# A change to a kernel

A Trainium2 kernel in Tile for eight cores. Each change is traced through the code before it is run; then its result is given, and at the end why.

## The inputs

From the reference program:

~~~python
kernel_name = 'mk_macaron_d1_jaxref_r4_a2a419'
~~~

The reference program's inputs, by name, type and shape, before any split over the cores:

~~~text
L0_attn_x: bfloat16 [4, 2048, 256]
L0_attn_Wq: bfloat16 [256, 256]
L0_attn_bq: bfloat16 [256]
L0_attn_Wk: bfloat16 [256, 256]
L0_attn_bk: bfloat16 [256]
L0_attn_Wv: bfloat16 [256, 256]
L0_attn_bv: bfloat16 [256]
L0_attn_Wo: bfloat16 [256, 256]
L0_attn_bo: bfloat16 [256]
L0_ffn_router_w: bfloat16 [256, 8]
L0_ffn_w1: bfloat16 [256, 1024]
L0_ffn_b1: bfloat16 [1024]
L0_ffn_w2: bfloat16 [1024, 256]
L0_ffn_b2: bfloat16 [256]
~~~

## The kernel

This version passes the check below. Parts that the changes do not touch are left out, as marked.

~~~python
import numpy as np
import ml_dtypes
import concourse.bass as bass
import concourse.tile as tile
from concourse import mybir
from concourse.libnrt import PhysicalAddress, logical_to_physical_core_id
from concourse.kernels.custom_comms.operand import get_peer_info
ACT = mybir.ActivationFunctionType
ALU = mybir.AluOpType
AX = mybir.AxisListType
F32 = mybir.dt.float32
BF = mybir.dt.bfloat16
ET = mybir.EngineType
P = 128
D = 256
NH = 16
NT = 8
CT = 4
CW = CT * P
NF = 8
BLOCKS = ((0, 2), (2, 2), (4, 1), (5, 1), (6, 1), (7, 1))
SCALE = 0.25
EPS = 1e-5
GC0 = 0.7978845608028654
GC1 = 0.044715
HOLD = 1.001
PE_COLS = 1550
ACT_COLS = 400
SHIFT = 20.0
TINY = 1e-36
SUM_MIN = 1e-30
SUM_MAX = 1e33
def input_shard_spec():
    return {"L0_attn_x": (("core_a", "core_b"), "hbm", None)}
def _constants():
    half = 8
    inv = 1.0 / 10000.0 ** (np.arange(half, dtype=np.float32) / half)
    ang = np.outer(np.arange(2048, dtype=np.float32), inv)
    ang = np.concatenate([ang, ang], axis=-1)
    cs = np.concatenate([np.cos(ang), np.sin(ang)], axis=-1).astype(np.float32)
    table = np.zeros((8, 4, 32, 1024), np.float32)
    for r in range(8):
        own = cs[(r % 2) * 1024 : (r % 2 + 1) * 1024]
        own = own.reshape(P, NT, 32).transpose(2, 1, 0).reshape(32, 1024)
        table[r] = own
    ident = np.eye(P, dtype=np.float32).astype(ml_dtypes.bfloat16)
    fold = np.zeros((P, P), np.float32)
    for p in range(P):
        for m in range(P):
            if p // 32 == m // 32 and p % 16 == m % 16:
                fold[p, m] = 1.0
    fold = fold.astype(ml_dtypes.bfloat16)
    sel = np.zeros((P, 68), np.float32)
    for j in range(4):
        for d in range(16):
            sel[32 * j + d, 16 * j + d] = 1.0
        sel[32 * j + 16, 64 + j] = 1.0
    spread = np.zeros((P, 3, P), np.float32)
    for m in range(P):
        spread[32 * (m // 32) + 16, 0, m] = 1.0
        if m % 32 < 16:
            for b in range(2):
                spread[64 * b + 16 * (m // 32) + m % 32, 1 + b, m] = 1.0
    spread = spread.reshape(P, 3 * P).astype(ml_dtypes.bfloat16)
    return table.reshape(1024, 1024), np.concatenate([ident, fold, sel.astype(ml_dtypes.bfloat16)], axis=1), spread
def _route(arm, dst_rank):
    rank = arm.logical % 8
    base = arm.logical - rank
    phys = logical_to_physical_core_id(base + dst_rank, arm.pa.node_id)
    info = get_peer_info(arm.pa, PhysicalAddress.from_phys(phys, node_id=arm.pa.node_id))
    return info.peer_pid, info.peer_routing_id, info.peer_dma_mask
def kernel(tc, ins, outs):
    nc = tc.nc
    table_np, mats_np, spread_np = _constants()
    d_table = nc.inline_tensor(table_np, name="rope_table")
    d_spread = nc.inline_tensor(spread_np, name="spread_bf")
    d_mats = nc.inline_tensor(mats_np, name="mats_bf")
    pid = nc.sync.partition_id()
    x_in = ins["L0_attn_x"][0].rearrange("(p n) d -> p n d", n=NT)
    out_view = outs[0].rearrange("b (h p n) d -> (b h) p n d", h=2, n=NT)
    import contextlib
    with contextlib.ExitStack() as es:
        cp = es.enter_context(tc.sbuf_pool(name="const", bufs=1))
        wp = es.enter_context(tc.sbuf_pool(name="work", bufs=2))
        ptp = es.enter_context(tc.sbuf_pool(name="pt", bufs=4))
        ps_a = es.enter_context(tc.psum_pool(name="ps_a", bufs=1))
        ps_m = es.enter_context(tc.psum_pool(name="ps_m", bufs=1))
        def ctile(shape, dt, name):
            return cp.tile(shape, dt, name=name, tag=name)
        def pmisc(shape, dt, name):
            return ps_m.tile(shape, dt, name=name, tag="misc")
        def pacc(shape, dt, name):
            return ps_a.tile(shape, dt, name=name, tag="acc")
        def pbig(shape, dt, name):
            return ps_s[-1].tile(shape, dt, name=name, tag="s")
        ps_s = []
        xp = [ctile([P, CT, D], BF, f"x{c}") for c in range(2)]
        wraw = {k: ctile([P, 2, D], BF, f"raw{k}") for k in ("Wk", "Wq", "Wv", "Wo")}
        mats = ctile([P, 2 * P + 68], BF, "mats")
        ident, fold, sel = mats[:, 0:P], mats[:, P : 2 * P], mats[:, 2 * P :]
        w1 = ctile([P, 2, 1024], BF, "w1")
        w2 = ctile([P, NF, D], BF, "w2")
        b1r = ctile([NF, P], BF, "b1r")
        blk = ctile([NF, NF, P], BF, "blk")
        rw = ctile([P, 2, 8], BF, "rw")
        rope = ctile([P, 1024], F32, "rope")
        rows = ctile([1, 5, D], BF, "rows")
        def wview(k):
            return ins[k].rearrange("(c p) f -> p c f", p=P)
        nc.sync.dma_start(out=xp[0][:, 0:2, :], in_=x_in[:, 0:2, :])
        nc.scalar.dma_start(out=xp[0][:, 2:4, :], in_=x_in[:, 2:4, :])
        nc.sync.dma_start(out=mats[:], in_=d_mats[:, :])
        nc.scalar.dma_start(out=wraw["Wk"][:], in_=wview("L0_attn_Wk"))
        nc.sync.dma_start(out=wraw["Wq"][:], in_=wview("L0_attn_Wq"))
        nc.scalar.dma_start(out=w1[:], in_=wview("L0_ffn_w1"))
        nc.sync.dma_start(out=b1r[:], in_=ins["L0_ffn_b1"][:].rearrange("(t p) -> t p", p=P))
        nc.sync.dma_start(out=rw[:], in_=wview("L0_ffn_router_w"))
        nc.sync.dma_start(out=wraw["Wv"][:], in_=wview("L0_attn_Wv"))
        nc.sync.dma_start(out=wraw["Wo"][:], in_=wview("L0_attn_Wo"))
        nc.sync.dma_start(out=xp[1][:], in_=x_in[:, CT:, :])
        nc.sync.dma_start(out=w2[:], in_=wview("L0_ffn_w2"))
        nc.sync.dma_start(out=rope[:], in_=d_table[bass.ds(pid * P, P), :])
        spread = ctile([P, 3, P], BF, "spread")
        nc.sync.dma_start(out=spread[:], in_=d_spread[:, :].rearrange("p (k m) -> p k m", k=3))
        for i, k in enumerate(["L0_ffn_b2", "L0_attn_bq", "L0_attn_bk", "L0_attn_bv", "L0_attn_bo"]):
            nc.gpsimd.dma_start(out=rows[0:1, i, :], in_=ins[k][:].unsqueeze(0))
        warm = ctile([P, CW], BF, "warm")
        nc.vector.memset(warm[:], 0.0)
        ones = ctile([1, CW], BF, "ones")
        nc.vector.memset(ones[:], 1.0)
        nhalf = ctile([P, CT], F32, "nhalf")
        nc.gpsimd.memset(nhalf[:], -0.5)
        va = [ctile([P, CT, NH, 32], BF, f"va{c}") for c in range(4)]
        kT = [ctile([P, 4, CW], BF, f"kT{c}") for c in range(4)]
        qT = [ctile([P, 4, CW], BF, f"qT{c}") for c in range(2)]
        b1 = ctile([P, NF], F32, "b1")
        wT = {}
        bqk = {k: ctile([P, 4], F32, f"P{k}") for k in ("bq", "bk")}
        bvb = ctile([P, D], F32, "bvb")
        x1 = [ctile([P, CT, D], F32, f"x1_{c}") for c in range(2)]
        x2 = ctile([P, NT, D], F32, "x2")
        part = [ctile([P, CW], F32, f"part{g}") for g in range(4)]
        early = ctile([P, 16 * (NT - 1) + 3 * P], F32, "early")
        recs = early[:, : 16 * (NT - 1)].rearrange("p (g t j) -> p g t j", g=4, j=4)
        rect = ctile([P, 6], F32, "rect")
        recl = ctile([P, 4], BF, "recl")
        recb = ctile([P, P], F32, "recb")
        tiny = ctile([1, 4], BF, "tiny")
        nc.gpsimd.memset(tiny[:], TINY)
        woP = ctile([P, 4, D], BF, "woP")
        lim = ctile([P, 4], F32, "lim")
        onec = ctile([P, 1], F32, "onec")
        nc.gpsimd.memset(onec[:], 1.0)
        okc = ctile([1, 1], F32, "okc")
        oks = ctile([1, 8, 1], F32, "oks")
        bad = ctile([1, 1], mybir.dt.int32, "bad")
        euler = ctile([P, 1, 8], F32, "euler")
        nc.gpsimd.memset(euler[:], float(np.e))
        def ln_pair_stats(src, a, b, mv, st, tag, stats=True):
            r = wp.tile([P, 2], F32, name=f"rs{tag}{a}", tag="rs", bufs=6)
            for t in range(a, b) if stats else ():
                nc.vector.bn_stats(st[:, t, :], src[:, t, :])
            for t in range(a, b):
                nc.vector.bn_aggr(mv[:, t, :], st[:, t, :])
            (nc.vector if b - a == 1 else nc.gpsimd).tensor_scalar(r[:, : b - a], mv[:, a:b, 1], EPS, None, op0=ALU.add)
            nc.gpsimd.tensor_tensor(r[:, : b - a], r[:, : b - a], nhalf[:, : b - a], op=ALU.pow)
            return r
        def ln_pair_norm(src, dst, a, b, mv, r):
            for t in range(a, b):
                nc.vector.tensor_scalar(dst[:, t, :], src[:, t, :], mv[:, t, 0:1], r[:, t - a : t - a + 1],
                                  op0=ALU.subtract, op1=ALU.mult)
        def early_sums():
            nc.vector.tensor_reduce(rect[:, 4:5], early[:], axis=AX.X, op=ALU.min)
            nc.vector.tensor_reduce(rect[:, 5:6], early[:], axis=AX.X, op=ALU.max)
        def safe_sums():
            nc.vector.tensor_copy(rect[:, 0:4], recl[:])
            nc.vector.tensor_reduce(lim[:, 0:1], rect[:], axis=AX.X, op=ALU.min)
            nc.vector.tensor_reduce(lim[:, 1:2], rect[:], axis=AX.X, op=ALU.max)
            nc.vector.tensor_scalar(lim[:, 2:3], lim[:, 0:1], 1.0 / SUM_MAX, None, op0=ALU.is_ge)
            nc.vector.scalar_tensor_tensor(lim[:, 3:4], lim[:, 1:2], 1.0 / SUM_MIN, lim[:, 2:3],
                                           op0=ALU.is_le, op1=ALU.mult)
        def ln_gen(src, dst, n, tag, before=None, between=None):
            st = wp.tile([P, CT, 6], F32, name=f"st{tag}", tag="st")
            mv = wp.tile([P, CT, 2], F32, name=f"mv{tag}", tag="mv")
# ... lines 185 to 197 left out
        def layernorm(*args, **kw):
            run(ln_gen(*args, **kw))
        work = [0]
        def mm(out, lhsT, rhs, **kw):
            work[0] += rhs.free_size() * rhs.partition_size() // P
            nc.tensor.matmul(out, lhsT=lhsT, rhs=rhs, **kw)
        def tr(out, src, idn):
            work[0] += P
            nc.tensor.transpose(out, src, idn)
        def transpose_gen(src, n, tag, out, pool=None, copy=None):
            w = n * P
            dst = wp.tile([P, 2, w], BF, name=f"tT{tag}", tag=f"tT{n}")
            ps = (pool or pmisc)([P, 2, w], BF, f"tp{tag}")
            for t in range(n):
                if t == 2:
                    yield HOLD
                for c in range(2):
                    tr(ps[:, c, t * P : (t + 1) * P], src[:, t, c * P : (c + 1) * P], ident)
            (copy or nc.vector.tensor_copy)(dst[:], ps[:])
            out.append(dst)
            yield 99
        def transposed(*args, **kw):
            out = []
            run(transpose_gen(*args, out, **kw))
            return out[0]
        def router_mm(xnT, n, tag, lp):
            for t in range(n):
                for c in range(2):
                    mm(lp[:, t, :], lhsT=xnT[:, c, t * P : (t + 1) * P], rhs=rw[:, c, :],
                       start=(c == 0), stop=(c == 1))
            top = wp.tile([P, CT, 8], F32, name=f"rt{tag}", tag="rt")
            d = wp.tile([P, CT, 2], F32, name=f"rd{tag}", tag="rd")
            for t in range(n):
                nc.vector.max(top[:, t, :], lp[:, t, :])
            nc.vector.tensor_tensor(d[:, :n], top[:, :n, 0:2], top[:, :n, 0:1].to_broadcast([P, n, 2]), op=ALU.subtract)
            nc.gpsimd.tensor_tensor(d[:, :n], euler[:, :, 0:2].to_broadcast([P, n, 2]), d[:, :n], op=ALU.pow)
            return d
        def router_w(d, n, tag):
            z = wp.tile([P, CT, 1], F32, name=f"rz{tag}", tag="rz")
            w = wp.tile([P, CT, 1], F32, name=f"rw{tag}", tag="rwt", bufs=4)
            nc.vector.tensor_tensor(z[:, :n], d[:, :n, 0:1], d[:, :n, 1:2], op=ALU.add)
            nc.vector.reciprocal(z[:, :n], z[:, :n])
            nc.vector.scalar_tensor_tensor(d[:, :n], d[:, :n], 0.5, z[:, :n].to_broadcast([P, n, 2]),
                                           op0=ALU.mult, op1=ALU.mult)
            nc.vector.tensor_tensor(w[:, :n], d[:, :n, 0:1], d[:, :n, 1:2], op=ALU.add)
            return w
        def router_last(xnT, lp):
            top = wp.tile([P, 8], F32, name="toplast", tag="toplast", bufs=1)
            d = wp.tile([P, 4], F32, name="dlast", tag="dlast", bufs=1)
            for c in range(2):
                mm(lp[:, 0, :], lhsT=xnT[:, c, :], rhs=rw[:, c, :], start=(c == 0), stop=(c == 1))
            nc.vector.max(top[:], lp[:, 0, :])
            nc.vector.tensor_scalar(d[:, 0:2], top[:, 0:2], top[:, 0:1], None, op0=ALU.subtract)
            nc.gpsimd.tensor_tensor(d[:, 0:2], euler[:, 0, 0:2], d[:, 0:2], op=ALU.pow)
            return d
        def router_last_w(d):
            nc.vector.tensor_scalar(d[:, 2:3], d[:, 0:1], d[:, 1:2], 2.0, op0=ALU.add, op1=ALU.mult)
            nc.vector.reciprocal(d[:, 2:3], d[:, 2:3])
            nc.vector.tensor_scalar(d[:, 3:4], d[:, 1:2], d[:, 2:3], None, op0=ALU.mult)
            w = wp.tile([P, CT, 1], F32, name="wlast", tag="rwt", bufs=4)
            nc.vector.scalar_tensor_tensor(w[:, 0, :], d[:, 0:1], d[:, 2:3], d[:, 3:4], op0=ALU.mult, op1=ALU.add)
            return w
        def ffn2_mm(ps, hT, t):
            mm(ps, lhsT=ones[:, :P], rhs=rows[0:1, 0, :], start=True, stop=False)
            for f in range(NF):
                mm(ps, lhsT=hT[:, f, t * P : (t + 1) * P], rhs=w2[:, f, :], start=False, stop=(f == NF - 1))
                if f % 2 == 1 and f < NF - 1:
                    yield HOLD
        def run(gen):
            for _ in gen:
                pass
        def hidden_direct(xnT, tag, after):
            hT = wp.tile([P, NF, CW], BF, name=f"hT{tag}", tag="hT4", bufs=2)
            for f in range(NF):
                ps = pbig([P, CW], F32, f"hp{tag}{f}")
                for c in range(2):
                    nc.tensor.matmul(ps[:], lhsT=w1[:, c, f * P : (f + 1) * P], rhs=xnT[:, c, :],
                                     start=(c == 0), stop=(c == 1))
                nc.scalar.activation(hT[:, f, :], ps[:], ACT.Gelu_apprx_tanh, bias=b1[:, f : f + 1])
                after(f)
            return hT
        def hidden_last(xnT, tag):
            hT = wp.tile([P, NF, P], BF, name=f"hT{tag}", tag="hT1", bufs=1)
            for a in range(2):
                ps = hidden_bias[a]
                for f in range(4):
                    for c in range(2):
                        mm(ps[:, f, :], lhsT=w1[:, c, (4 * a + f) * P : (4 * a + f + 1) * P], rhs=xnT[:, c, :],
                           start=False, stop=(c == 1 and f == 3))
                nc.scalar.activation(hT[:, 4 * a : 4 * a + 4, :], ps[:], ACT.Gelu_apprx_tanh)
            return hT
# ... lines 289 to 291 left out
        def prep_hidden_bias():
            for a in range(2):
                ps = pbig([P, 4, P], F32, f"hplast{a}")
                mm(ps[:], lhsT=b1r[:], rhs=blk[:, 4 * a : 4 * a + 4, :], start=True, stop=False)
                hidden_bias.append(ps)
        def hidden_tanh(xnT, n, tag, out):
            w = n * P
            hT = wp.tile([P, NF, w], BF, name=f"hT{tag}", tag=f"hT{n}", bufs=2 if n == 4 else 1)
# ... lines 300 to 302 left out
            if npair == 1:
                for f0 in (0, k):
                    ps = pmisc([P, k, w], F32, f"hp{tag}{f0}")
                    for b in range(k):
                        if b == k // 2:
                            yield HOLD
                        for c in range(2):
                            mm(ps[:, b, :], lhsT=w1[:, c, (f0 + b) * P : (f0 + b + 1) * P], rhs=xnT[:, c, :],
                               start=(c == 0), stop=(c == 1))
                    nc.vector.tensor_tensor(hT[:, f0 : f0 + k, :], ps[:],
                                            b1[:, f0 : f0 + k].unsqueeze(2).to_broadcast([P, k, w]), op=ALU.add)
                    if f0 == 0:
                        yield 99
                v = wp.tile([P, s, w], BF, name=f"gv{tag}", tag="gv")
                nc.vector.tensor_tensor(v[:], hT[:], hT[:], op=ALU.mult)
                nc.vector.tensor_scalar(v[:], v[:], GC1, 1.0, op0=ALU.mult, op1=ALU.add)
                nc.vector.tensor_tensor(v[:], v[:], hT[:], op=ALU.mult)
                yield 299
                yield 99
                th = wp.tile([P, s, w], BF, name=f"gt{tag}", tag="gt")
                nc.scalar.activation(th[:], v[:], ACT.Tanh, scale=GC0)
                work[0] -= ACT_COLS
                yield 99
                nc.vector.tensor_scalar(th[:], th[:], 1.0, 0.5, op0=ALU.add, op1=ALU.mult)
                nc.vector.tensor_tensor(hT[:], th[:], hT[:], op=ALU.mult)
                yield 99
                out.append(hT)
                return
            vs, ths = {}, {}
            def span(p):
                return hT[:, p * s : (p + 1) * s, :]
            def square(p, a):
                if a == 0:
                    vs[p] = wp.tile([P, s, w], BF, name=f"gv{tag}{p}", tag="gv")
                h = hT[:, p * s + a * k : p * s + (a + 1) * k, :]
                nc.gpsimd.tensor_tensor(vs[p][:, a * k : (a + 1) * k, :], h, h, op=ALU.mult)
            def cubic(p):
                nc.vector.tensor_scalar(vs[p][:], vs[p][:], GC1, 1.0, op0=ALU.mult, op1=ALU.add)
                nc.vector.tensor_tensor(vs[p][:], vs[p][:], span(p), op=ALU.mult)
            def tanh(p):
                ths[p] = wp.tile([P, s, w], BF, name=f"gt{tag}{p}", tag="gt")
                nc.scalar.activation(ths[p][:], vs[p][:], ACT.Tanh, scale=GC0)
                work[0] -= ACT_COLS
            def finish(p):
                nc.vector.tensor_scalar(ths[p][:], ths[p][:], 1.0, 0.5, op0=ALU.add, op1=ALU.mult)
                nc.vector.tensor_tensor(span(p), ths[p][:], span(p), op=ALU.mult)
            for p in range(npair + 2):
                if p < npair:
                    for a in range(2):
# ... lines 352 to 354 left out
                        for i, (b, c) in enumerate(mms):
                            if i == len(mms) // 2:
                                yield HOLD
                            mm(ps[:, b, :], lhsT=w1[:, c, (f0 + b) * P : (f0 + b + 1) * P], rhs=xnT[:, c, :],
                               start=(c == 0), stop=(c == 1))
                        nc.vector.tensor_tensor(hT[:, f0 : f0 + k, :], ps[:],
# ... lines 361 to 380 left out
        def prep_weight(ps, k):
            for i in range(2):
                for o in range(2):
                    tr(ps[:, i, o * P : (o + 1) * P], wraw[k][:, o, i * P : (i + 1) * P], ident)
        def prep_qk(k):
            ps = pbig([P, 2, D], BF, f"wps{k}")
            prep_weight(ps, k)
            t = ctile([P, 2, NH, 32], BF, f"T{k}")
            v = ps[:].rearrange("p c (h d) -> p c h d", d=16)
            nc.scalar.copy(t[:, :, :, 0:16], v)
            nc.scalar.activation(t[:, :, :, 16:24], v[:, :, :, 8:16], ACT.Copy, scale=-1.0)
            nc.scalar.copy(t[:, :, :, 24:32], v[:, :, :, 0:8])
            wT[k] = t
        def prep_vo():
            ps = pbig([P, 2, 2, D], BF, "wpsvo")
            t = ctile([P, 2, 2, D], BF, "Tvo")
            for i, k in enumerate(("Wv", "Wo")):
                prep_weight(ps[:, i], k)
                wT[k] = t[:, i]
            nc.vector.tensor_copy(t[:], ps[:])
        def prep_bias_rows():
            for i, k in ((1, "bq"), (2, "bk")):
                t = ctile([1, NH, 32], BF, f"T{k}")
                v = rows[0:1, i, :].rearrange("p (h d) -> p h d", d=16)
                nc.gpsimd.tensor_copy(t[:, :, 0:16], v)
                nc.gpsimd.tensor_scalar(t[:, :, 16:24], v[:, :, 8:16], -1.0, None, op0=ALU.mult)
                nc.gpsimd.tensor_copy(t[:, :, 24:32], v[:, :, 0:8])
                wT[k] = t
        def prep_bias():
            ps = pacc([P, 8 + D], F32, "bps")
            for i, k in ((0, "bq"), (1, "bk")):
                for g in range(4):
                    mm(ps[:, 4 * i + g : 4 * i + g + 1], lhsT=wT[k][0:1, 4 * g : 4 * g + 4, :],
                                     rhs=ones[0:1, 0:1], start=True, stop=True)
            mm(ps[:, 8:], lhsT=ones[0:1, :P], rhs=rows[0:1, 3, :], start=True, stop=True)
            def evacuate():
                nc.vector.tensor_copy(bqk["bq"][:], ps[:, 0:4])
                nc.vector.tensor_copy(bqk["bk"][:], ps[:, 4:8])
                nc.vector.tensor_copy(bvb[:], ps[:, 8:])
            return evacuate
        def proj_mm(w, g, xnT, ps):
            for i in range(2):
                mm(ps[:], lhsT=wT[w][:, i, 4 * g : 4 * g + 4, :], rhs=xnT[:, i, :],
                                 start=(i == 0), stop=(i == 1))
                if i == 0:
                    yield HOLD
        def k_group(c, g, xnT, pool):
            ps = pool([P, CW], F32, f"pk{c}{g}")
            yield from proj_mm("Wk", g, xnT, ps)
            nc.vector.scalar_tensor_tensor(kT[c][:, g, :], ps[:], bqk["bk"][:, g : g + 1],
                                           rope[:, c * CW : (c + 1) * CW], op0=ALU.add, op1=ALU.mult)
            yield 199
        def q_group_a(c, g, xnT, pool, out):
            ps = pool([P, CW], F32, f"pq{c}{g}")
            yield from proj_mm("Wq", g, xnT, ps)
            r = wp.tile([P, CW], BF, name=f"rp{c}{g}", tag="rp")
            nc.vector.scalar_tensor_tensor(r[:], ps[:], bqk["bq"][:, g : g + 1],
                                           rope[:, c * CW : (c + 1) * CW], op0=ALU.add, op1=ALU.mult)
            out.append(r)
        def q_group_b(c, g, r, pool, copy):
            ps = pool([P, CW], F32, f"pf{c}{g}")
            mm(ps[:], lhsT=fold, rhs=r[:], start=True, stop=True)
            copy(qT[c][:, g, :], ps[:])
        def q_group(c, g, xnT, pool):
            out = []
            yield from q_group_a(c, g, xnT, pool, out)
            yield 199
            q_group_b(c, g, out[0], pool, nc.vector.tensor_copy)
            yield 199
        def v_proj(c, xnT, pools):
            for t0, pool in ((0, pools[0]), (2, pools[1])):
                ps = pool([P, 2, D], F32, f"pv{c}{t0}")
                for b in range(2):
# ... lines 454 to 456 left out
                    for i in range(2):
                        mm(ps[:, b, :], lhsT=xnT[:, i, t * P : (t + 1) * P], rhs=wT["Wv"][:, i, :],
                                         start=(i == 0), stop=(i == 1))
                for b in range(2):
# ... lines 461 to 463 left out
        def exchange(c):
            with tc.collective(replica_groups=[list(range(8))], shared_outs=[kT[2 + c][:], va[2 + c][:]], sems=1,
                               alternate_barrier_sems=True) as cc:
                (recv,) = cc.sems
                for arm in tc.SwitchCoreId([ET.Pool], n=128):
                    peer_pid, rid, mask = _route(arm, (arm.logical % 8) ^ 1)
                    cc.remote_dma(kT[2 + c][:], kT[c][:], remote_sem=recv, pid=peer_pid, routing_id=rid, dma_engine_mask=mask)
                    cc.remote_dma(va[2 + c][:], va[c][:], remote_sem=recv, pid=peer_pid, routing_id=rid, dma_engine_mask=mask)
                    n = 2 * bin(mask).count("1")
                    cc.wait_inc(recv, n, acquire=[kT[2 + c][:], va[2 + c][:]])
        def share_flag():
            with tc.collective(replica_groups=[list(range(8))], shared_outs=[oks[:]], sems=1) as cc:
                (recv,) = cc.sems
                cc.remote_dma_broadcast_einops(oks[:], okc[:], remote_sem=recv, repeat="R p f -> S p R f")
                cc.wait_inc(recv, 16, acquire=[oks[:]])
        def gather(y, rbuf, t0, n, last=False, redo=False):
            q = nc.gpsimd if redo else nc.sync
            (nc.scalar if last else q).dma_start(out=out_view[0][:, t0 : t0 + n, :], in_=y[:])
            with tc.collective(replica_groups=[list(range(8))], shared_outs=[rbuf[:]], sems=1,
                               alternate_barrier_sems=True) as cc:
                (recv,) = cc.sems
                for arm in tc.SwitchCoreId([ET.Pool, ET.SP], n=128):
# ... lines 486 to 501 left out
            def seg(name, q0, n, kts, partial):
                m = 512 // n
                for g in range(4):
                    for i in range(0, len(kts), m):
                        for j in range(4):
                            units.append(dict(seg=name, q0=q0, n=n, g=g, j=j, kts=kts[i : i + m], first=i == 0,
                                              last=i + m >= len(kts), partial=partial, id=len(units)))
# ... lines 509 to 514 left out
        tiles = mk_tiles()
        acc_now = [None]
        def emit_qk(b, extra=0):
            s = pbig([P, 3, CW], F32, f"s{b['id']}")
            for x in range(extra):
                nc.tensor.matmul(s[:, x % 3, :], lhsT=warm[:, :P], rhs=warm[:], start=True, stop=True)
            for m in range(4):
                for x, u in enumerate(b["units"]):
# ... lines 523 to 526 left out
                    nc.tensor.matmul(s[:, x, m * n : (m + 1) * n],
                                     lhsT=kT[kc][32 * j : 32 * j + 32, g, kk * P : (kk + 1) * P],
                                     rhs=qT[u["q0"] // CW][32 * j : 32 * j + 32, g, u["q0"] % CW : u["q0"] % CW + n],
                                     start=True, stop=True, tile_position=(32 * j, 0))
            b["s"] = s
        def emit_exp(b):
            k = len(b["units"])
            pt = ptp.tile([P, 3, CW], BF, name=f"p{b['id']}", tag="pt")
            nc.scalar.activation(pt[:, :k, :], b["s"][:, :k, :], ACT.Exp, scale=SCALE, bias=-SHIFT)
            for x, u in enumerate(b["units"]):
                u["p"] = pt[:, x, :]
        def emit_pv(units):
            if units[0]["first"] and units[0]["j"] == 0:
                acc_now[0] = ps_a.tile([P, CW], F32, name=f"acc{units[0]['id']}", tag="acc")
            acc = acc_now[0]
            for m in range(4):
                for u in units:
# ... lines 544 to 547 left out
                    nc.tensor.matmul(acc[32 * j : 32 * j + 32, :n], lhsT=va[kc][:, kk, 4 * g + j, :],
                                     rhs=u["p"][:, m * n : (m + 1) * n],
                                     start=(u["first"] and m == 0), stop=(u["last"] and m == len(u["kts"]) - 1),
                                     tile_position=(0, 32 * j))
            u = units[-1]
            if not (u["last"] and u["j"] == 3):
                return None
            n, g = u["n"], u["g"]
            if u["seg"] == NT + 1 and g == 3:
                return acc
            with tc.high_priority():
# ... lines 559 to 564 left out
                fin = wp.tile([P, 2 * P], BF, name=f"fin{u['id']}", tag="fin", bufs=4)
                if u["partial"] == 2:
                    nc.vector.scalar_tensor_tensor(fin[:, :n], acc[:, :n], TINY, part[g][:, u["q0"] : u["q0"] + n],
                                                   op0=ALU.add, op1=ALU.add)
                else:
                    nc.vector.tensor_scalar(fin[:, :n], acc[:, :n], TINY, None, op0=ALU.add)
                return fin
        ctx_of = {}
        done_g = {}
        def norm_gen(fin, t0, n, g, name):
            if g == 0:
                ctx_of[t0] = wp.tile([P, n, D], BF, name=f"ctx{name}", tag=f"ctxq{t0}", bufs=1)
            ctx = ctx_of[t0]
            yield 99
            ps = pmisc([P, n, 68], F32, f"nz{name}{g}")
            for t in range(n):
                mm(ps[:, t, :], lhsT=fin[:, t * P : (t + 1) * P], rhs=sel, start=True, stop=True)
            rec = recs[:, g, t0 : t0 + n, :]
            nc.vector.reciprocal(rec, ps[:, :, 64:68])
            nc.vector.tensor_tensor(
                ctx[:, :, g * 64 : (g + 1) * 64].rearrange("p t (j d) -> p t j d", d=16),
                ps[:, :, 0:64].rearrange("p t (j d) -> p t j d", d=16),
                rec.unsqueeze(3).to_broadcast([P, n, 4, 16]), op=ALU.mult)
            done_g[t0] = done_g.get(t0, 0) + 1
        def norm_last(fin, g):
            yield 99
            ps = pmisc([P, P], F32, f"nzl{g}")
            mm(ps[:], lhsT=spread[:, 0, :], rhs=fin[:, :P], start=True, stop=True)
            at = 16 * (NT - 1) + g * P
            if g == 0:
                ctx_of["T"] = wp.tile([P, 4, P], BF, name="ctxT", tag="anT", bufs=1)
            ctxT = ctx_of["T"]
            rec = early[:, at : at + P]
            nc.vector.reciprocal(rec, ps[:])
            nc.vector.tensor_tensor(ctxT[:, g, :], fin[:, :P], rec, op=ALU.mult)
            done_g[NT - 1] = g + 1
        last_sums = []
        pending = []
        def sum_last(units):
            pending.extend(units)
            if done_g.get(NT - 1, 0) < 3:
                return
            if not last_sums:
                last_sums.append(pmisc([P, 4], F32, "sums"))
                mm(last_sums[0][:], lhsT=ones[:, :P], rhs=tiny[:], start=True, stop=False)
            while pending:
                u = pending.pop(0)
                for m in range(4):
                    end = u["last"] and u["j"] == 3 and m == 3
                    mm(last_sums[0][:, u["j"] : u["j"] + 1], lhsT=u["p"][:, m * P : (m + 1) * P],
                       rhs=va[0][:, 0, 0, 16:17], start=False, stop=end)
            if end:
                with nc.allow_low_precision(reason="operand of a bf16 matmul"):
                    nc.vector.reciprocal(recl[:], last_sums[0][:])
        def normalize_last(acc, ps, dps):
            for j in range(4):
                mm(ps[32 * j : 32 * j + 32, :], lhsT=recl[:, j : j + 1].to_broadcast([P, 32]), rhs=ident,
                   start=True, stop=True, tile_position=(0, 32 * j))
            nc.vector.tensor_copy(recb[:], ps)
            nc.vector.tensor_tensor(ctx_of["T"][:, 3, :], acc[:, :P], recb[:], op=ALU.mult)
            warm_up(dps, 1)
            done_g[NT - 1] = 4
        def project_last(ps):
            ctxT = ctx_of["T"]
            mm(ps, lhsT=ones[:, :P], rhs=rows[0:1, 4, :], start=True, stop=False)
            for g in range(3):
                mm(ps, lhsT=ctxT[:, g, :], rhs=woP[:, g, :], start=False, stop=False)
        def spread_wo():
            for i in range(2):
                ps = pmisc([P, 2, D], F32, f"wop{i}")
                for b in range(2):
                    mm(ps[:, b, :], lhsT=spread[:, 1 + b, :], rhs=wT["Wo"][:, i, :], start=True, stop=True)
                    if b == 0:
                        yield HOLD
                nc.vector.tensor_copy(woP[:, 2 * i : 2 * i + 2, :], ps[:])
                yield 99
        def warm_up(ps, n):
            for i in range(n):
                mm(ps[:], lhsT=warm[:, :P], rhs=warm[:], start=True, stop=True)
        def exact_head(t, g, j, dst):
            rows_j = slice(32 * j, 32 * j + 32)
            tag = f"e{t}{g}{j}"
            mx = wp.tile([P, 4], F32, name=f"mx{tag}", tag="mx")
            ss = []
            for x in range(2):
                s = pbig([P, 2, CW], F32, f"s{tag}{x}")
                for y in range(2):
                    mm(s[:, y, :], lhsT=qT[t // CT][rows_j, g, (t % CT) * P : (t % CT + 1) * P],
                                     rhs=kT[2 * x + y][rows_j, g, :], start=True, stop=True, tile_position=(32 * j, 0))
                nc.vector.tensor_reduce(mx[:, x : x + 1], s[:].rearrange("p a w -> p (a w)"), axis=AX.X, op=ALU.max)
                ss.append(s)
            nc.vector.tensor_tensor(mx[:, 2:3], mx[:, 0:1], mx[:, 1:2], op=ALU.max)
            nc.vector.tensor_scalar(mx[:, 3:4], mx[:, 2:3], -SCALE, None, op0=ALU.mult)
            acc = pacc([P, 32], F32, f"acc{tag}")
            for x in range(2):
                pt = ptp.tile([P, 2, CW], BF, name=f"p{tag}{x}", tag="pt")
                nc.scalar.activation(pt[:], ss[x][:], ACT.Exp, scale=SCALE, bias=mx[:, 3:4])
                tp = pmisc([P, 2, CW], BF, f"tp{tag}{x}")
                for kt in range(8):
                    c, kk = divmod(kt, CT)
                    tr(tp[:, c, kk * P : (kk + 1) * P], pt[:, c, kk * P : (kk + 1) * P], ident)
                pT = ptp.tile([P, 2, CW], BF, name=f"pT{tag}{x}", tag="pt")
                nc.vector.tensor_copy(pT[:], tp[:])
                for kt in range(8):
                    c, kk = divmod(kt, CT)
                    mm(acc[:], lhsT=pT[:, c, kk * P : (kk + 1) * P], rhs=va[2 * x + c][:, kk, 4 * g + j, :],
                                     start=(x == 0 and kt == 0), stop=(x == 1 and kt == 7))
            nc.vector.reciprocal(mx[:, 0:1], acc[:, 16:17])
            nc.vector.tensor_scalar(dst, acc[:, 0:16], mx[:, 0:1], None, op0=ALU.mult)
        def finish_gen(t0, n, last, rbuf, mark=""):
            tag = f"q{t0}{mark}"
            if last:
                ps = tail_po[0]
                mm(ps, lhsT=ctx_of["T"][:, 3, :], rhs=woP[:, 3, :], start=False, stop=True)
                nc.vector.tensor_tensor(x2[:, t0, :], ps, x1[t0 // CT][:, t0 % CT, :], op=ALU.add)
                yield 99
            else:
                out = []
                yield from transpose_gen(ctx_of[t0], n, f"c{tag}", out)
                cT = out[0]
            for a in range(0, n, 2) if not last else ():
                k = min(2, n - a)
                ps = pmisc([P, k, D], F32, f"po{tag}{a}")
                for b in range(k):
                    t = a + b
                    mm(ps[:, b, :], lhsT=ones[:, :P], rhs=rows[0:1, 4, :], start=True, stop=False)
                    for i in range(2):
                        mm(ps[:, b, :], lhsT=cT[:, i, t * P : (t + 1) * P], rhs=wT["Wo"][:, i, :],
                                         start=False, stop=(i == 1))
                    if b < k - 1:
                        yield HOLD
                T = t0 + a
                nc.vector.tensor_tensor(x2[:, T : T + k, :], ps[:], x1[T // CT][:, T % CT : T % CT + k, :], op=ALU.add)
                yield 199 if a + 2 < n else 99
            if last:
# ... lines 700 to 702 left out
            xn = wp.tile([P, n, D], BF, name=f"xn{tag}", tag=f"xn{n}", bufs=2 if n == 4 else 1)
            yield from ln_gen(src, xn, n, tag, between=safe_sums if last else None)
            if last:
# ... lines 706 to 710 left out
                cnt = pacc([1, 1], F32, "cnt")
                mm(cnt[:], lhsT=lim[:, 3:4], rhs=onec[:], start=True, stop=True)
                nc.scalar.copy(okc[:], cnt[:])
                share_flag()
# ... lines 715 to 725 left out
            y = wp.tile([P, n, D], BF, name=f"y{tag}", tag=f"yq{t0}", bufs=1)
            for t in range(n):
                ps = pmisc([P, D], F32, f"fp{tag}{t}")
                yield from ffn2_mm(ps[:], hT, t)
                nc.vector.scalar_tensor_tensor(y[:, t, :], ps[:], w[:, t, :], x2[:, t0 + t, :],
                                               op0=ALU.mult, op1=ALU.add)
                yield 99
            gather(y, rbuf, t0, n, last, bool(mark))
        def chunk1_gen(hT, wl):
            w = wl[0]
            pss = {}
            for t0 in range(0, CT, 2):
# ... lines 738 to 742 left out
                for b in range(2):
                    nc.vector.scalar_tensor_tensor(x1[1][:, t0 + b, :], ps[:, b, :], w[:, t0 + b, :], xp[1][:, t0 + b, :],
                                                   op0=ALU.mult, op1=ALU.add)
                yield 199 if t0 == 0 else 99
            xn = wp.tile([P, CT, D], BF, name="anB", tag="xn4", bufs=2)
# ... lines 748 to 759 left out
        with tc.manual_schedule(engines={ET.PE, ET.Activation, ET.DVE, ET.Pool}):
            start_pool = contextlib.ExitStack()
            ps_f = start_pool.enter_context(tc.psum_pool(name="ps_f", bufs=1))
            ps_s.append(start_pool.enter_context(tc.psum_pool(name="ps_start", bufs=3)))
            ffn_ps = [ps_f.tile([P, k, D], F32, name=f"ff{i}", tag=f"ff{i}") for i, k in enumerate((2, 1, 1))]
            wps = pacc([P, CW], F32, "warmps")
            dummy = wp.tile([P, 1], F32, name="dummy", tag="dummy", bufs=1)
            nc.scalar.activation(dummy[:], warm[:, 0:1], ACT.Gelu_apprx_tanh)
            warm_up(wps, 8)
            def bias2(i):
                k = 2 if i == 0 else 1
                nc.tensor.matmul(ffn_ps[i][:], lhsT=ones[:, :P], rhs=rows[0:1, 0:1, :].to_broadcast([1, k, D]),
                                 start=True, stop=False)
            pss = [ffn_ps[max(t - 1, 0)][:, t % 2 if t < 2 else 0, :] for t in range(CT)]
            def half_transpose(src, dst, ps, h, copy):
                for t in range(2 * h, 2 * h + 2):
                    for c in range(2):
                        nc.tensor.transpose(ps[:, c, (t % 2) * P : (t % 2 + 1) * P], src[:, t, c * P : (c + 1) * P], ident)
                copy(dst[:, :, h * 2 * P : (h + 1) * 2 * P], ps[:])
            xn = wp.tile([P, CT, D], BF, name="xnA", tag="xn4", bufs=2)
            st = wp.tile([P, CT, 6], F32, name="stA", tag="st")
            mv = wp.tile([P, CT, 2], F32, name="mvA", tag="mv")
            xnT = wp.tile([P, 2, CW], BF, name="tTA", tag="tT4")
# ... lines 783 to 791 left out
            b1ps = pmisc([P, NF], BF, "b1ps")
            nc.tensor.transpose(b1ps[:], b1r[:], ident[:NF, :NF])
            nc.scalar.copy(b1[:], b1ps[:])
            prep_bias_rows()
# ... lines 796 to 798 left out
            def ffn2_f(hT, f, t):
                nc.tensor.matmul(pss[t], lhsT=hT[:, f, t * P : (t + 1) * P], rhs=w2[:, f, :],
                                 start=False, stop=(f == NF - 1 and t > 0))
            keep = {}
            xnB = wp.tile([P, CT, D], BF, name="xnB", tag="xn4", bufs=2)
            def after(f):
                if f == 0:
                    lp = pmisc([P, CT, 8], F32, "lpA")
                    keep["d"] = router_mm(xnT, CT, "A", lp)
                    nc.gpsimd.tensor_copy(blk[:], ident[0:NF, 0:NF].unsqueeze(2).to_broadcast([NF, NF, P]))
                if f == 1:
                    keep["evac"] = prep_bias()
                if f == 3:
                    keep["evac"]()
                    stB = wp.tile([P, CT, 6], F32, name="stB", tag="st")
                    mvB = wp.tile([P, CT, 2], F32, name="mvB", tag="mv")
# ... lines 815 to 829 left out
            def residual(t):
                nc.vector.scalar_tensor_tensor(x1[0][:, t, :], pss[t], w[:, t, :], xp[0][:, t, :],
                                               op0=ALU.mult, op1=ALU.add)
            xn = wp.tile([P, CT, D], BF, name="anA", tag="anA", bufs=1)
            an = wp.tile([P, 2, CW], BF, name="anT", tag="anT", bufs=1)
            sta = wp.tile([P, CT, 6], F32, name="sta", tag="st")
            mva = wp.tile([P, CT, 2], F32, name="mva", tag="mv")
# ... lines 837 to 840 left out
            rl = {t: wp.tile([P, 2], F32, name=f"rsa{t}", tag="rs", bufs=6) for t in (2, 3)}
            def last_aggr(t):
                nc.vector.bn_aggr(mva[:, t, :], sta[:, t, :])
            def last_rstd(t):
                nc.vector.tensor_scalar(rl[t][:, 0:1], mva[:, t, 1:2], EPS, None, op0=ALU.add)
                nc.gpsimd.tensor_tensor(rl[t][:, 0:1], rl[t][:, 0:1], nhalf[:, 0:1], op=ALU.pow)
# ... lines 847 to 859 left out
            def after_b(f):
                if f == 3:
                    half_transpose(xn, an, pmisc([P, 2, 2 * P], BF, "tpa0"), 0, nc.vector.tensor_copy)
                if f == 4:
                    half_transpose(xn, an, pacc([P, 2, 2 * P], BF, "tpa1"), 1, nc.vector.tensor_copy)
                if f == 6:
                    run(q_group_a(0, 0, an, pmisc, rq))
                if f == 7:
                    run(k_group(0, 0, an, pacc))
                    q_group_b(0, 0, rq[0], pmisc, nc.vector.tensor_copy)
            hB = hidden_direct(xnTB, "B", after_b)
            nc.scalar.activation(dummy[:], nhalf[:, 0:1], ACT.Exp)
            start_pool.close()
            ps_s.append(es.enter_context(tc.psum_pool(name="ps_s", bufs=2, reuse_waits="tile")))
            emit_qk(tiles[0])
            emit_exp(tiles[0])
            run(v_proj(0, an, (pmisc, pacc)))
            def router_b_gen():
                lp = pmisc([P, CT, 8], F32, "lpB")
                d = router_mm(xnTB, CT, "B", lp)
                yield 99
                yield 99
                yield 99
                wB.append(router_w(d, CT, "B"))
                yield 99
            wB = []
            def start_gen():
                yield from k_group(0, 1, an, pmisc)
                yield from q_group(0, 1, an, pmisc)
                yield from k_group(0, 2, an, pmisc)
                yield from q_group(0, 2, an, pmisc)
                yield from k_group(0, 3, an, pmisc)
                exchange(0)
                yield from q_group(0, 3, an, pmisc)
# ... lines 894 to 896 left out
            def dummies():
                debt[0] = max(debt[0] + PE_COLS - 3 * CW // 2 - work[0], -CW // 2)
                work[0] = 0
                extra = min(max(round(debt[0] / CW), 0), 3)
                debt[0] -= extra * CW
                return extra
# ... lines 903 to 919 left out
            def pump_norm():
                if norms and safe[0]:
                    started[0] = next(norms[0], None) is not None
                    if not started[0]:
                        norms.pop(0)
                        skip[0] = 0
                        return True
                return False
# ... lines 928 to 947 left out
                        def late(t0=t0, n=n, direct=(t0 == 7)):
                            while done_g.get(t0, 0) < 4:
                                yield 99
                            yield from finish_gen(t0, n, direct, rbufs[t0])
# ... lines 952 to 982 left out
        with tc.If(unsafe != 0, preferred_fallthrough_block=False):
            for t in range(NT):
                t0, n = next((a, b) for a, b in BLOCKS if a <= t < a + b)
                if t == t0:
                    ctx_of[t0] = wp.tile([P, n, D], BF, name=f"ctxr{t0}", tag=f"ctxq{t0}", bufs=1)
# ... lines 988 to 993 left out
~~~

## The check

Each version is built for the chip and then run in the instruction-level simulator with its race detector on. The run must end, and the outputs must be finite and agree with the reference within bounds. A version can fail by a data race, a semaphore race, a deadlock, NaN or inf, wrong values, a read of memory that it has not written, or a refusal by the build. The simulator fills memory that was never written with NaN and refuses most reads of bytes that still belong to an earlier tile. Tile gives a tile its slot at its first write; tiles of one tag take their slots in the order in which the code first writes them, while other ready work may be reordered; a deadlock over slots is found when the kernel is built. The race detector takes semaphore waits and drains, with what follows from them, as order. Queue order serves between TensorE's matmuls and transposes, except in the row-tile case below; on another engine it does not order a compute instruction's write after an earlier compute instruction's read, whatever the distance. It also counts as data races, when nothing orders them, two engines on one PSUM bank and 32-partition quadrant, reads included; two matmuls from different row tiles of one tiling mode into one bank and quadrant; and two Pool instructions in which different Q7 cores both read or both write the same 16 partitions, the cores being counted from each operand's start partition. A wait on an engine's compute instruction covers its earlier compute instructions. Most reads of SBUF or PSUM bytes last written under another tensor's name are refused, padding included.

## Change 1, to the kernel above

~~~diff
--- before.py
+++ after.py
@@ -55,13 +55,12 @@
         for d in range(16):
             sel[32 * j + d, 16 * j + d] = 1.0
         sel[32 * j + 16, 64 + j] = 1.0
-    spread = np.zeros((P, 3, P), np.float32)
+    spread = np.zeros((P, 2, P), np.float32)
     for m in range(P):
-        spread[32 * (m // 32) + 16, 0, m] = 1.0
         if m % 32 < 16:
             for b in range(2):
-                spread[64 * b + 16 * (m // 32) + m % 32, 1 + b, m] = 1.0
-    spread = spread.reshape(P, 3 * P).astype(ml_dtypes.bfloat16)
+                spread[64 * b + 16 * (m // 32) + m % 32, b, m] = 1.0
+    spread = spread.reshape(P, 2 * P).astype(ml_dtypes.bfloat16)
     return table.reshape(1024, 1024), np.concatenate([ident, fold, sel.astype(ml_dtypes.bfloat16)], axis=1), spread
 def _route(arm, dst_rank):
     rank = arm.logical % 8
@@ -82,7 +81,7 @@
     with contextlib.ExitStack() as es:
         cp = es.enter_context(tc.sbuf_pool(name="const", bufs=1))
         wp = es.enter_context(tc.sbuf_pool(name="work", bufs=2))
-        ptp = es.enter_context(tc.sbuf_pool(name="pt", bufs=4))
+        ptp = es.enter_context(tc.sbuf_pool(name="pt", bufs=5))
         ps_a = es.enter_context(tc.psum_pool(name="ps_a", bufs=1))
         ps_m = es.enter_context(tc.psum_pool(name="ps_m", bufs=1))
         def ctile(shape, dt, name):
@@ -120,8 +119,8 @@
         nc.sync.dma_start(out=xp[1][:], in_=x_in[:, CT:, :])
         nc.sync.dma_start(out=w2[:], in_=wview("L0_ffn_w2"))
         nc.sync.dma_start(out=rope[:], in_=d_table[bass.ds(pid * P, P), :])
-        spread = ctile([P, 3, P], BF, "spread")
-        nc.sync.dma_start(out=spread[:], in_=d_spread[:, :].rearrange("p (k m) -> p k m", k=3))
+        spread = ctile([P, 2, P], BF, "spread")
+        nc.sync.dma_start(out=spread[:], in_=d_spread[:, :].rearrange("p (k m) -> p k m", k=2))
         for i, k in enumerate(["L0_ffn_b2", "L0_attn_bq", "L0_attn_bk", "L0_attn_bv", "L0_attn_bo"]):
             nc.gpsimd.dma_start(out=rows[0:1, i, :], in_=ins[k][:].unsqueeze(0))
         warm = ctile([P, CW], BF, "warm")
@@ -140,14 +139,13 @@
         x1 = [ctile([P, CT, D], F32, f"x1_{c}") for c in range(2)]
         x2 = ctile([P, NT, D], F32, "x2")
         part = [ctile([P, CW], F32, f"part{g}") for g in range(4)]
-        early = ctile([P, 16 * (NT - 1) + 3 * P], F32, "early")
+        early = ctile([P, 16 * (NT - 1) + 12], F32, "early")
         recs = early[:, : 16 * (NT - 1)].rearrange("p (g t j) -> p g t j", g=4, j=4)
         rect = ctile([P, 6], F32, "rect")
         recl = ctile([P, 4], BF, "recl")
         recb = ctile([P, P], F32, "recb")
         tiny = ctile([1, 4], BF, "tiny")
         nc.gpsimd.memset(tiny[:], TINY)
-        woP = ctile([P, 4, D], BF, "woP")
         lim = ctile([P, 4], F32, "lim")
         onec = ctile([P, 1], F32, "onec")
         nc.gpsimd.memset(onec[:], 1.0)
@@ -586,17 +584,26 @@
                 ps[:, :, 0:64].rearrange("p t (j d) -> p t j d", d=16),
                 rec.unsqueeze(3).to_broadcast([P, n, 4, 16]), op=ALU.mult)
             done_g[t0] = done_g.get(t0, 0) + 1
+        def spread_heads(ps, rec):
+            for j in range(4):
+                mm(ps[32 * j : 32 * j + 32, :], lhsT=rec[:, j : j + 1].to_broadcast([P, 32]), rhs=ident,
+                   start=True, stop=True, tile_position=(0, 32 * j))
         def norm_last(fin, g):
             yield 99
-            ps = pmisc([P, P], F32, f"nzl{g}")
-            mm(ps[:], lhsT=spread[:, 0, :], rhs=fin[:, :P], start=True, stop=True)
-            at = 16 * (NT - 1) + g * P
+            ss = pmisc([P, 4], F32, f"nsl{g}")
+            mm(ss[:], lhsT=fin[:, :P], rhs=sel[:, 64:68], start=True, stop=True)
             if g == 0:
                 ctx_of["T"] = wp.tile([P, 4, P], BF, name="ctxT", tag="anT", bufs=1)
             ctxT = ctx_of["T"]
-            rec = early[:, at : at + P]
-            nc.vector.reciprocal(rec, ps[:])
-            nc.vector.tensor_tensor(ctxT[:, g, :], fin[:, :P], rec, op=ALU.mult)
+            rec = early[:, 16 * (NT - 1) + 4 * g : 16 * (NT - 1) + 4 * g + 4]
+            nc.vector.reciprocal(rec, ss[:])
+            low = wp.tile([P, 4], BF, name=f"low{g}", tag="low")
+            nc.vector.tensor_copy(low[:], rec)
+            if g < 2:
+                yield 99
+            ps = pmisc([P, P], F32, f"nzl{g}")
+            spread_heads(ps, low)
+            nc.vector.tensor_tensor(ctxT[:, g, :], fin[:, :P], ps[:], op=ALU.mult)
             done_g[NT - 1] = g + 1
         last_sums = []
         pending = []
@@ -617,23 +624,23 @@
                 with nc.allow_low_precision(reason="operand of a bf16 matmul"):
                     nc.vector.reciprocal(recl[:], last_sums[0][:])
         def normalize_last(acc, ps, dps):
-            for j in range(4):
-                mm(ps[32 * j : 32 * j + 32, :], lhsT=recl[:, j : j + 1].to_broadcast([P, 32]), rhs=ident,
-                   start=True, stop=True, tile_position=(0, 32 * j))
+            spread_heads(ps, recl)
             nc.vector.tensor_copy(recb[:], ps)
             nc.vector.tensor_tensor(ctx_of["T"][:, 3, :], acc[:, :P], recb[:], op=ALU.mult)
             warm_up(dps, 1)
             done_g[NT - 1] = 4
         def project_last(ps):
-            ctxT = ctx_of["T"]
+            ctxT, woP = ctx_of["T"], ctx_of["wo"]
             mm(ps, lhsT=ones[:, :P], rhs=rows[0:1, 4, :], start=True, stop=False)
             for g in range(3):
                 mm(ps, lhsT=ctxT[:, g, :], rhs=woP[:, g, :], start=False, stop=False)
         def spread_wo():
+            woP = wp.tile([P, 4, D], BF, name="woP", tag="anA", bufs=1)
+            ctx_of["wo"] = woP
             for i in range(2):
                 ps = pmisc([P, 2, D], F32, f"wop{i}")
                 for b in range(2):
-                    mm(ps[:, b, :], lhsT=spread[:, 1 + b, :], rhs=wT["Wo"][:, i, :], start=True, stop=True)
+                    mm(ps[:, b, :], lhsT=spread[:, b, :], rhs=wT["Wo"][:, i, :], start=True, stop=True)
                     if b == 0:
                         yield HOLD
                 nc.vector.tensor_copy(woP[:, 2 * i : 2 * i + 2, :], ps[:])
@@ -675,7 +682,7 @@
             tag = f"q{t0}{mark}"
             if last:
                 ps = tail_po[0]
-                mm(ps, lhsT=ctx_of["T"][:, 3, :], rhs=woP[:, 3, :], start=False, stop=True)
+                mm(ps, lhsT=ctx_of["T"][:, 3, :], rhs=ctx_of["wo"][:, 3, :], start=False, stop=True)
                 nc.vector.tensor_tensor(x2[:, t0, :], ps, x1[t0 // CT][:, t0 % CT, :], op=ALU.add)
                 yield 99
             else:
~~~

### Trace

1. The hunks in order.
 - `_constants`: `spread` goes from 3 to 2 planes. The sum-row plane is dropped and the two Wo planes move from 1+b to b.
 - `ptp`: bufs 4 to 5, for tag "pt" tiles of [P, 3, 512] BF.
 - `spread` tile and its DMA: [P, 3, P] to [P, 2, P], `k=2`.
 - `early`: 112+384 columns to 112+12. The const tile `woP` is removed.
 - `spread_heads(ps, rec)` is added: four column-tile matmuls against `ident`.
 - `norm_last`: a [P, 4] sums tile `ss`, a reciprocal into `early`, a bf16 `low` (tag "low", bufs 2), one more yield for g<2, then a [P, P] PSUM tile.
 - `normalize_last`: its loop becomes a call of `spread_heads`.
 - `project_last`, `spread_wo`, `finish_gen`: `woP` now lives in `wp` under tag "anA", bufs=1, held in `ctx_of["wo"]`.

2. Space per partition. The pt pool gains 3·512·2 = 3072 bytes. `spread` gives back 256, `early` 1984 − 512 = 1472 (124·4 = 496, 512 after padding), `woP` 4·256·2 = 2048. `low` adds two slots of 8 bytes, at 32 each after padding: 64. The net is 3072+64−256−1472−2048 = −640 bytes. Tag "anA" held [P, CT, D] BF = 2048 bytes and the new `woP` is also 2048, so its slot does not grow. No space refusal comes from this.

3. The spread table. numpy gives (128, 2, 128), reshaped to 128×256; the DMA views it as `(k m)` with k=2, m=128, matching the tile. Wo plane b has `spread[64*b + 16*(m//32) + m%32, b, m]`, the old 1+b contents. The reader is `spread[:, b, :]`, b in 0, 1. Plane 0's old reader in `norm_last` is gone, so no printed reader is left with index 2.

4. Arithmetic of `norm_last`. `mm(ss[:], lhsT=fin[:, :P], rhs=sel[:, 64:68])` gives ss[q, j] = Σp fin[p, q]·sel[p, 64+j]. The table sets `sel[32*j+16, 64+j] = 1.0`, so ss[q, j] = fin[32j+16, q], the sum of head j for query q. After the reciprocal, `spread_heads` computes out[32j+m, q] = Σk low[k, j]·ident[k, q] = low[q, j]. The old value at partition 32j+m was 1/fin[32j+16, q]: the same quantity in the same layout. The product with `fin[:, :P]` therefore agrees for g = 0, 1, 2. Feature rows 17 to 31 of each quadrant are still scaled by a finite number and meet zero rows of `woP`.

5. Precision: does rounding the reciprocal to bf16 hurt? The relative error is at most about 2^-8, common to one head and query, and one multiplication by 1.0 in `ident` adds nothing. Group 3 already takes that route through the bf16 `recl`, and ctxT itself is bf16. Only the last 128-query block is affected, through an attention branch added to `x1`. This is small against bf16 noise already there.

6. Legality. Lhs and rhs of both matmuls are bf16. The four outputs start at partitions 0, 32, 64, 96 with tile_position (0, 32j), M=32, K=128. They share row tile 0, so they are different column tiles in separate quadrants of one bank, and each `start=True` clears only its own quadrant. The Trainium skill states that zero regions are bank × written quadrants on trn2. The final `tensor_tensor` has one PSUM input (`ps`) and one SBUF input. `nc.vector.tensor_copy(low[:], rec)` is a plain fp32-to-bf16 copy, as several printed copies already are; `allow_low_precision` wraps a reciprocal with a bf16 output, and here the reciprocal writes fp32.

7. PSUM tag "misc", one slot. For g=0: next 1 yields; next 2 writes `ss`, reads it in the reciprocal, copies `low`, yields; next 3 takes `ps`. Does another user between nexts 2 and 3 break it? `ss` has had its last reader before the yield, so its slot is releasable. `low` lives in SBUF. Resumption goes through `pump_norm`, which tests `safe[0]`, so `ps` is not opened inside another generator's HOLD. For g=2 both tiles come in one next: PE writes `ss`, DVE reads and copies, PE waits on `low`, DVE multiplies. Each wait points to an instruction emitted earlier, so there is no cycle.

8. The `done_g` protocol. `sum_last` keeps `pending` until `done_g` reaches 3, and pending units hold their "pt" tiles. Does the new yield postpone g=2? A 128-wide group has m = 512/128 = 4 k-tiles per unit; if it spans all 16 k-tiles, it has 4 chunks × 4 j = 16 units, over five tiles of three. The exact batching is in `mk_tiles` and the pumping partly in `pump`, both left out. Norms of g=0 and g=1 take three nexts instead of two, with a group's worth of steps each; g=2 keeps its two nexts, because of `if g < 2`. The pt pool has 5 slots, one more than before, so the hold on exp tiles is looser. No printed line makes a deadlock here.

9. `early` coverage. Recs fill 4·7·4 = 112 columns. The last block fills 112..115, 116..119, 120..123, and the width is 124. `early_sums` reduces all 124, and each column is written once g=2 is done. Its call is in omitted lines, but g=2 completes at the same kind of point as before. The min/max test still covers all 128 queries × 4 heads × 3 groups.

10. `woP` under "anA". The earlier tile is `xn` named "anA", whose printed last readers are the `half_transpose(xn, an, ...)` calls at f==3 and f==4 in `after_b`. Is `woP` first written after those? `spread_wo` yields HOLD and 99, so it is a pumped generator of the attention phase, but its call site is not printed. If so, the slot is free long before, and the copy waits on transposes already issued. `chunk1_gen` has its "anB" tile under "xn4", so it does not take the slot. Were `woP` written ahead of "anA", the single slot would deadlock; no printed line suggests that.

11. Does `woP` get fully written under its own name? i=0 writes columns 0:2 and i=1 writes 2:4, all 128 partitions, so `woP[:, 0..3, :]` is complete. `project_last` reads 0..2 and `finish_gen` reads 3 through `ctx_of["wo"]`. The key is set at the first next of `spread_wo`; the old code needed that write earlier too. Keys "wo" and "T" do not clash with the integer t0 keys, and the recovery block resets only integer ones.

12. Lifetimes and pacing. `fin` (bufs=4) is held one pump longer for g=0 and 1, with later groups several tiles behind. `low` has two slots: low2 reuses low0's, whose readers were issued two groups earlier. `ctxT` ("anT") is first written later than before, which only relaxes its wait on `an`. `work[0]` now counts 4+512 columns instead of 128; `extra` stays clamped to 0..3, and dummies write `s[:, x % 3, :]`, overwritten with start=True.

13. Weighing. Algebra, space, coverage and operand rules all close. The riskiest new access is the first write of `woP` into the "anA" slot; it closes on `half_transpose(xn, an, ...)` in `after_b`, save for the unseen call site of `spread_wo`. Next is the mid-norm yield, closed by `ss` having its last reader before it, and by `if norms and safe[0]` for the resumption. The expectation is that the version passes.

Verdict before the run: it passes the check (chance of passing: 86 in 100).

### Result

The version passed the check.

## Why change 1 passed

A near version deadlocked:

~~~text
concourse.bass_interp.DeadlockException: Deadlock detected!
Tile tpq6_5851 (needed by I-5852, InstMatmult from kernel.py::204) is waiting for a slot of tag 'misc' of pool 'ps_m' (bufs=1); all of that tag's slots are held by nzl0_5844.
If the tiles on a line above must be live at the same time, raise bufs= for their tag or give some of them another tag.
Core 0, ins I-5853, InstMatmult from kernel.py::204 deadlocked waiting for instruction I-5852, InstMatmult from kernel.py::204 to start in instruction I-5853
Core 0, ins I-5854, InstTensorCopy from kernel.py::214 deadlocked waiting for instruction I-5853, InstMatmult from kernel.py::204 to complete in instruction I-5854
[cut]
~~~

From that version to this one:

~~~diff
--- before.py
+++ after.py
@@ -591,17 +591,18 @@
         def norm_last(fin, g):
             yield 99
-            ps = pmisc([P, P + 4], F32, f"nzl{g}")
-            mm(ps[:, P:], lhsT=fin[:, :P], rhs=sel[:, 64:68], start=True, stop=True)
+            ss = pmisc([P, 4], F32, f"nsl{g}")
+            mm(ss[:], lhsT=fin[:, :P], rhs=sel[:, 64:68], start=True, stop=True)
             if g == 0:
                 ctx_of["T"] = wp.tile([P, 4, P], BF, name="ctxT", tag="anT", bufs=1)
             ctxT = ctx_of["T"]
             rec = early[:, 16 * (NT - 1) + 4 * g : 16 * (NT - 1) + 4 * g + 4]
-            nc.vector.reciprocal(rec, ps[:, P:])
+            nc.vector.reciprocal(rec, ss[:])
             low = wp.tile([P, 4], BF, name=f"low{g}", tag="low")
             nc.vector.tensor_copy(low[:], rec)
             if g < 2:
                 yield 99
-            spread_heads(ps[:, :P], low)
-            nc.vector.tensor_tensor(ctxT[:, g, :], fin[:, :P], ps[:, :P], op=ALU.mult)
+            ps = pmisc([P, P], F32, f"nzl{g}")
+            spread_heads(ps, low)
+            nc.vector.tensor_tensor(ctxT[:, g, :], fin[:, :P], ps[:], op=ALU.mult)
             done_g[NT - 1] = g + 1
         last_sums = []
~~~

The easiest place to break is the one-slot tag: `pmisc` gives every tile tag "misc" in `ps_m`, opened with `bufs=1`, and `norm_last` now has a `yield 99` in its middle for g < 2. Tile's rule, that a slot is given at first write and freed only after the tile's last accessor, decides the case.

Here `ss` is finished before that yield: its last reader is `nc.vector.reciprocal(rec, ss[:])`, and only SBUF tiles, `low`, `fin` and `ctxT`, cross it. `ps = pmisc([P, P], F32, f"nzl{g}")` comes after the yield and is written and read with no further yield. Another generator may take "misc" in between.

The near version had one tile, `pmisc([P, P + 4], F32, f"nzl{g}")`, holding the sums before the yield and the spread after it. The message shows the result: `tpq6_5851`, the transpose tile of block 6 from `transpose_gen`, waits for "misc", "held by nzl0_5844", g = 0. Its transpose stands on the PE ahead of `spread_heads`, under `tc.manual_schedule` that includes `ET.PE`, so `nzl0` likely cannot get the accesses that would release it. Tile found the cycle at build, so nothing of that version reached a chip.

The trace in hindsight. The forecast was right. Step 7 decided it: `ss` has its last reader before the yield, and no PSUM tile of the norm crosses it. Its support, "so `ps` is not opened inside another generator's HOLD", leans on `pump_norm`, whose callers are left out. The near run shows that block 6's transpose does come between the two halves.

Step 13 is false in rank: "The riskiest new access is the first write of `woP`"; the true one is the "misc" tile around the mid-norm yield, which it put second.

Recounted: 3072+64−256−1472−2048 = −640, and 112+12 = 124, both right. Steps 8, 9 and 10 rested on left-out lines (`mk_tiles`, `pump`, the calls of `early_sums` and `spread_wo`). The pass settles those doubts for the simulator, including the "anA" slot and the bf16 `low`.

To carry over. When a yield other than a guarded `HOLD` is put inside a generator that uses a PSUM tag with bufs=1, check that no tile of that tag has accesses on both sides of it, since other generators may first-write the same tag in between.
